# A change to a kernel

A Trainium2 kernel in Tile for eight cores. Each change is traced through the code before it is run; then its result is given, and at the end why.

## The inputs

From the reference program:

~~~python
kernel_name = 'mk_adaln_d1_jaxref_r4_3fd88b'
_drawn_inputs = setup_float32
def setup_float32(seed: int=0):
    np.random.seed(seed)
    _w = jnp.asarray
    def _L0_attn_setup():
        import jax, jax.numpy as jnp
        import numpy as np
        D_MODEL = 256
        NHEAD = 16
        D_K = D_MODEL // NHEAD
        MAX_REL = 256
        key = jax.random.key(0)
        ks = jax.random.split(key, 6)
        B, S = (4, 512)
        s = 1.0 / np.sqrt(D_MODEL)
        x = jax.random.normal(ks[0], (B, S, D_MODEL), dtype=jnp.float32)
        W_qkv = jax.random.normal(ks[1], (D_MODEL, 3 * D_MODEL), dtype=jnp.float32) * s
        b_qkv = jnp.zeros((3 * D_MODEL,), dtype=jnp.float32)
        W_out = jax.random.normal(ks[2], (D_MODEL, D_MODEL), dtype=jnp.float32) * s
        b_out = jnp.zeros((D_MODEL,), dtype=jnp.float32)
        rel_bias = jax.random.normal(ks[3], (2 * MAX_REL + 1, NHEAD), dtype=jnp.float32) * 0.02
        return {'x': x, 'W_qkv': W_qkv, 'b_qkv': b_qkv, 'W_out': W_out, 'b_out': b_out, 'rel_bias': rel_bias}
    _L0_attn_in = _L0_attn_setup()
    def _L0_ffn_setup():
        import jax, jax.numpy as jnp
        import numpy as np
        B, S, H, E, K, I = (4, 512, 256, 8, 2, 1024)
        GATE_EPS = 1e-06
        LN_EPS = 1e-05
        key = jax.random.key(0)
        k0, k1, k2, k3 = jax.random.split(key, 4)
        x = jax.random.normal(k0, (B, S, H), jnp.float32)
        gate_w = jax.random.normal(k1, (E, H), jnp.float32) * np.float32(np.sqrt(2.0 / (H + E)))
        expert_bias = jnp.zeros((E,), jnp.float32)
        w_up = jax.random.normal(k2, (E, I, H), jnp.float32) * np.float32(np.sqrt(2.0 / (H + I)))
        w_down = jax.random.normal(k3, (E, H, I), jnp.float32) * np.float32(np.sqrt(2.0 / (H + I)))
        return {'x': x, 'gate_w': gate_w, 'expert_bias': expert_bias, 'w_up': w_up, 'w_down': w_down}
    _L0_ffn_in = _L0_ffn_setup()
    _L0_c = _w((lambda *s: np.random.randn(*s).astype(np.float32) * 0.05)(8, 256))
    _L0_wmod = _w((lambda *s: np.random.randn(*s).astype(np.float32) * 0.05)(256, 6 * 256) * 256 ** (-0.5))
    _d = {'L0_attn_x': _L0_attn_in['x'], 'L0_attn_W_qkv': _L0_attn_in['W_qkv'], 'L0_attn_b_qkv': _L0_attn_in['b_qkv'], 'L0_attn_W_out': _L0_attn_in['W_out'], 'L0_attn_b_out': _L0_attn_in['b_out'], 'L0_attn_rel_bias': _L0_attn_in['rel_bias'], 'L0_ffn_gate_w': _L0_ffn_in['gate_w'], 'L0_ffn_expert_bias': _L0_ffn_in['expert_bias'], 'L0_ffn_w_up': _L0_ffn_in['w_up'], 'L0_ffn_w_down': _L0_ffn_in['w_down'], 'L0_c': _L0_c, 'L0_wmod': _L0_wmod}
    _x0 = _d['L0_attn_x']
    _d['L0_attn_x'] = jax.random.normal(jax.random.fold_in(jax.random.key(0), 1), (8, 512, 256), dtype=_x0.dtype)
    del _x0
    return _d
def setup_float32(seed=0):
    import zlib
    import numpy as np
    out = dict(_drawn_inputs(seed))
    spreads = {'L0_attn_b_qkv': (0.0, 0.1), 'L0_attn_b_out': (0.0, 0.1), 'L0_ffn_expert_bias': (0.0, 0.1)}
    factors = {'L0_attn_rel_bias': 62.397}
    for name, (base, spread) in spreads.items():
        noise = np.random.default_rng([zlib.crc32(name.encode()), seed]).standard_normal(out[name].shape)
        drawn = base * np.exp(spread * noise) if base else spread * noise
        out[name] = jnp.asarray(drawn.astype(out[name].dtype))
    for name, factor in factors.items():
        out[name] = (out[name] * factor).astype(out[name].dtype)
    return out
def setup_inputs():
    return {k: jnp.asarray(v).astype(jnp.bfloat16) for k, v in setup_float32(0).items()}
~~~

## The kernel

This version passes the check below. Parts that the changes do not touch are left out, as marked.

~~~python
import concourse.bass as bass
import concourse.tile as tile
from concourse import mybir
from concourse.masks import make_identity
from concourse.libnrt import PhysicalAddress, logical_to_physical_core_id
from concourse.replica_groups import get_dma_mask_from_physical
from contextlib import ExitStack
BF = mybir.dt.bfloat16
F16 = mybir.dt.float16
F32 = mybir.dt.float32
I32 = mybir.dt.int32
U32 = mybir.dt.uint32
ALU = mybir.AluOpType
ACT = mybir.ActivationFunctionType
AX = mybir.AxisListType
EN = mybir.EngineType
def input_shard_spec():
    m = ("core_a", "core_b", "hbm")
    return {"L0_attn_x": (m, None, None), "L0_c": (m, None)}
def kernel(tc, ins, outs):
    nc = tc.nc
    x_d = ins["L0_attn_x"]
    out = outs[0]
    S, D, H = 512, 256, 16
    V, G, A, P = nc.vector, nc.gpsimd, nc.scalar, nc.tensor
    with (
        tc.sbuf_pool(name="const", bufs=1) as cp,
        tc.sbuf_pool(name="work", bufs=1) as wp,
        tc.tile_pool(name="dram", bufs=1, space=bass.MemoryType.DRAM) as dp,
    ):
# ... lines 31 to 33 left out
        es2.enter_context(tc.manual_schedule(engines={EN.PE, EN.Activation, EN.DVE, EN.Pool, EN.SP}))
        rel_sb = cp.tile([128, 4, H], BF, name="rel_sb")
        x_sb = wp.tile([128, 4, D], BF, name="x_sb")
        cvec = cp.tile([128, 2], BF, name="cvec")
        wmod = cp.tile([128, 2, 1536], BF, name="wmod")
        rel_last = cp.tile([1, H], BF, name="rel_last")
        wqkv = cp.tile([128, 2, 768], BF, name="wqkv")
        bqkv = cp.tile([1, 768], BF, name="bqkv")
# ... lines 42 to 50 left out
        ident = cp.tile([128, 128], BF, name="ident")
        make_identity(nc, ident[:])
        ones = cp.tile([128, 512], BF, name="ones")
        V.memset(ones[:], 1.0)
        wqk = cp.tile([128, 2, 2, H, 32], BF, name="wqk")
        V.memset(wqk[:], 0.0)
        bqk = cp.tile([1, 2, H, 32], BF, name="bqk")
        V.memset(bqk[:], 0.0)
        epst = cp.tile([128, 1], F32, name="epst")
        V.memset(epst[:], 1e-5)
        v_sb = ap.tile([128, 4, H, 17], BF, name="v_sb")
        G.memset(v_sb[:, :, :, 16:17], 1.0)
        tri = cp.tile([128, 128], BF, name="tri")
        G.affine_select(out=tri[:], in_=ones[:, 0:128], pattern=[[1, 128]], compare_op=ALU.is_ge, fill=0.0, base=0, channel_multiplier=-1)
        bout = cp.tile([1, D], BF, name="bout")
        G.dma_start(out=bout[:], in_=ins["L0_attn_b_out"].rearrange("(o n) -> o n", o=1))
        ebias = cp.tile([8, 1], BF, name="ebias")
        G.dma_start(out=ebias[:], in_=ins["L0_ffn_expert_bias"].rearrange("(n o) -> n o", o=1))
        gate_n = cp.tile([8, D], BF, name="gate_n")
        G.dma_start(out=gate_n[:], in_=ins["L0_ffn_gate_w"][:, :])
        wout = cp.tile([128, 2, D], BF, name="wout")
        G.dma_start(out=wout[:], in_=ins["L0_attn_W_out"].rearrange("(t p) n -> p t n", p=128))
        io512 = cp.tile([128, 512], F16, name="io512")
        G.iota(io512[:], pattern=[[1, 512]], base=1, channel_multiplier=0, allow_small_or_imprecise_dtypes=True)
        io8 = cp.tile([128, 8], F32, name="io8")
        G.iota(io8[:], pattern=[[1, 8]], base=0, channel_multiplier=0, allow_small_or_imprecise_dtypes=True)
        identf = cp.tile([8, 8], F32, name="identf")
        onesf = cp.tile([8, 128], F32, name="onesf")
        G.memset(onesf[:], 1.0)
        rec = wp.tile([128, 4, 2, 2], F32, name="rec")
        for k in range(2):
            G.iota(rec[:, :, k, 0:1], pattern=[[128, 4], [1, 1]], base=1, channel_multiplier=1, allow_small_or_imprecise_dtypes=True)
        zrow = cp.tile([128, 16], F32, name="zrow")
        G.memset(zrow[:], 0.0)
        rec_d = [dp.tile([1024, 2], F32, name=f"rec_d{k}") for k in range(8)]
        ext_d = dp.tile([2, H, 1024], BF, name="ext_d")
        ext = cp.tile([H, 2, 1024], BF, name="ext")
        toep = ap.tile([128, H, 896], BF, name="toep")
        modr = cp.tile([128, 4, D], F32, name="modr")
        hT = ap.tile([128, 2, S], BF, name="hT")
        hTr = ap.tile([128, 2, S], BF, name="hTr")
        qk = ap.tile([128, 2, 4, S], BF, name="qk")
        bcol = cp.tile([128, 8], F32, name="bcol")
        xT = ap.tile([128, 2, S], BF, name="xT")
        o_nat = ap.tile([128, 4, D], BF, name="o_nat")
        oT = ap.tile([128, 2, S], BF, name="oT")
        psp = es.enter_context(tc.psum_pool(name="psS", bufs=3))
        psa = es.enter_context(tc.psum_pool(name="psA", bufs=2))
        def big(shape, dt=F32, name="big"):
            return psp.tile(shape, dt, name=name, tag="s")
        def small(shape, dt=F32, name="small"):
            return psa.tile(shape, dt, name=name, tag="a")
        pwm = small([128, 512], name="pwm")
        def warm(n):
            for _ in range(n):
                P.matmul(pwm[:], lhsT=ones[:, 0:128], rhs=ones[:], start=True, stop=True)
        warm(5)
        pe_ = big([H, 2, 512], name="pe_")
        peA, peB = pe_[:, 0, :], pe_[:, 1, :]
        pev = peA.rearrange("h (p t) -> h p t", t=4)
        P.matmul(peB[:, 0:255], lhsT=rel_sb[0:1, 0, :], rhs=ones[0:1, 0:255], start=True, stop=True)
        P.matmul(peB[:, 255:512], lhsT=rel_last[:], rhs=ones[0:1, 0:257], start=True, stop=True)
        for t in range(4):
            P.matmul(pev[:, :, t], lhsT=rel_sb[:, t, :], rhs=ident[:], start=True, stop=True)
        sc = cp.tile([128, 2], F32, name="sc")
        sch = cp.tile([128, 2], BF, name="sch")
        scl = cp.tile([128, 2], BF, name="scl")
# ... lines 118 to 120 left out
        def load_toep(h0, which=None):
            which = (0 if h0 < 4 else (h0 % 4) // 2) if which is None else which
            src = bass.AP(tensor=ext_d.tensor, offset=ext_d[which, h0:h0 + 1, 0:1].offset, ap=[[1, 128], [1024, 2], [1, 896]])
            nc.sync.dma_start(out=toep[:, h0:h0 + 2, :], in_=src)
        def rstd(mv, name):
            ln = wp.tile([128, 4], F32, name=name + "_ln")
            rs = wp.tile([128, 4], F32, name=name + "_rs")
            A.activation(ln[:], mv[:, :, 1], ACT.Ln, bias=epst[:])
            A.activation(rs[:], ln[:], ACT.Exp, scale=-0.5)
            return rs
        st1 = wp.tile([128, 4, 6], F32, name="st1")
        mv1 = wp.tile([128, 4, 2], F32, name="mv1")
# ... lines 133 to 137 left out
        A.activation(ext[:, 0, 255:767], peA, ACT.Exp)
        nc.sync.dma_start(out=ext_d[0], in_=ext[:, 0, :])
        nmr1 = wp.tile([128, 4], F32, name="nmr1")
        xn = ap.tile([128, 4, D], BF, name="xn")
        V.tensor_scalar(out=sc[:], in0=sc[:], scalar1=1.0, scalar2=None, op0=ALU.add)
        V.reciprocal(sc[:], sc[:])
        V.tensor_tensor(out=sc[:], in0=sc[:], in1=cvec[:], op=ALU.mult)
        V.tensor_copy(sch[:], sc[:])
        V.tensor_tensor(out=scl[:], in0=sc[:], in1=sch[:], op=ALU.subtract)
        V.scalar_tensor_tensor(out=nmr1[:], in0=mv1[:, :, 0], scalar=-1.0, in1=rs1[:], op0=ALU.mult, op1=ALU.mult)
# ... lines 148 to 151 left out
        modc = cp.tile([128, 2, 2, 2], F32, name="modc")
        def mod_cols(x):
            pc = small([128, 4], name="pc")
            for i in range(4):
                k = 0
                c = 6 * x + i
                for t in range(2):
                    for s_ in (sch, scl):
                        P.matmul(pc[:, i:i + 1], lhsT=wmod[:, t, c * 128:(c + 1) * 128], rhs=s_[:, t:t + 1], start=(k == 0), stop=(k == 3))
                        k += 1
            V.tensor_copy(modc[:, x], pc[:].rearrange("p (y z) -> p y z", y=2))
            V.tensor_scalar(out=modc[:, x, 1, :], in0=modc[:, x, 1, :], scalar1=1.0, scalar2=None, op0=ALU.add)
        warm(5)
        mod_cols(0)
        warm(2)
        load_toep(0)
        load_toep(2)
        nc.sync.dma_start(out=wmod[:, :, 512:1536], in_=wm_v[:, :, 512:1536])
        V.tensor_copy(wqk[:, :, :, :, 0:16], wqkv[:, :, 0:512].rearrange("p t (s h d) -> p t s h d", s=2, h=H))
        V.tensor_copy(bqk[:, :, :, 0:16], bqkv[:, 0:512].rearrange("p (s h d) -> p s h d", s=2, h=H))
        pT = [big([128, S], BF, name=f"pT{kh}") for kh in range(2)]
        for kh in range(2):
            for t in range(4):
# ... lines 175 to 177 left out
        for o_, i_ in ((hT[:, 0, :], pT[0][:]), (hTrv[:, 0], pTr[0])):
            V.tensor_scalar(out=o_, in0=i_, scalar1=modc[:, 0, 1, 0:1], scalar2=modc[:, 0, 0, 0:1], op0=ALU.mult, op1=ALU.add)
        for o_, i_ in ((hT[:, 1, :], pT[1][:]), (hTrv[:, 1], pTr[1])):
            A.activation(o_, i_, ACT.Identity, scale=modc[:, 0, 1, 1:2], bias=modc[:, 0, 0, 1:2])
        pb = small([128, 10])
        bqkf = bqk[:].rearrange("p s h d -> p (s h d)")
        for g in range(8):
            P.matmul(pb[:, g:g + 1], lhsT=bqkf[:, g * 128:(g + 1) * 128], rhs=ones[0:1, 0:1], start=True, stop=True)
        for c in range(2):
            P.matmul(pb[:, 8 + c:9 + c], lhsT=bqkv[:, 512 + c * 128:640 + c * 128], rhs=ones[0:1, 0:1], start=True, stop=True)
        V.tensor_copy(bcol[:], pb[:, 0:8])
        bvT = cp.tile([128, 2], BF, name="bvT")
        V.tensor_copy(bvT[:], pb[:, 8:10])
        wqkf = wqk[:].rearrange("p t s h d -> p t (s h d)")
        def qk_half(g, s):
            pq = small([128, S], name="pq")
            c0 = (s * 4 + g) * 128
            for kh in range(2):
                P.matmul(pq[:], lhsT=wqkf[:, kh, c0:c0 + 128], rhs=(hT, hTr)[s][:, kh, :], start=(kh == 0), stop=(kh == 1))
            if s == 0:
                V.tensor_scalar(out=qk[:, 0, g, :], in0=pq[:], scalar1=bcol[:, g:g + 1], scalar2=0.25, op0=ALU.add, op1=ALU.mult)
            else:
                V.tensor_scalar(out=qk[:, 1, g, :], in0=pq[:], scalar1=bcol[:, 4 + g:5 + g], scalar2=None, op0=ALU.add)
        def qk_first():
            pq = [big([128, S], name=f"pq{s_}") for s_ in range(2)]
            for s in range(2):
                c0 = s * 512
                for kh in range(2):
                    P.matmul(pq[s][:], lhsT=wqkf[:, kh, c0:c0 + 128], rhs=(hT, hTr)[s][:, kh, :], start=(kh == 0), stop=(kh == 1))
            V.tensor_scalar(out=qk[:, 0, 0, :], in0=pq[0][:], scalar1=bcol[:, 0:1], scalar2=0.25, op0=ALU.add, op1=ALU.mult)
            A.activation(qk[:, 1, 0, :], pq[1][:], ACT.Identity, bias=bcol[:, 4:5])
        def v_all():
            for i in range(2):
                pv = small([128, 2, D], name="pv")
                for a in range(2):
                    t = 2 * i + a
                    for kh in range(2):
                        P.matmul(pv[:, a, :], lhsT=hTr[:, kh, t * 128:(t + 1) * 128], rhs=wqkv[:, kh, 512:768], start=(kh == 0), stop=(kh == 1))
                V.tensor_copy(v_sb[:, 2 * i:2 * i + 2, :, 0:16], pv[:].rearrange("p t (h d) -> p t h d", h=H))
        scr = cp.tile([128, 2, 2, 128], BF, name="scr")
        sgn = cp.tile([128, 2, D], F32, name="sgn")
        mag = cp.tile([128, 2, D], F32, name="mag")
        woutg = cp.tile([128, 2, D], BF, name="woutg")
        boutg = cp.tile([128, D], BF, name="boutg")
        G.memset(boutg[:], 0.0)
        boutf = cp.tile([1, D], F32, name="boutf")
        gp = cp.tile([8, D], F32, name="gp")
        gs = cp.tile([8, D], F32, name="gs")
        gm = cp.tile([8, 4], F32, name="gm")
        gT = cp.tile([128, 2, 2, 8], BF, name="gT")
        GG = cp.tile([128, 2, 2, 8], BF, name="GG")
        woT = cp.tile([128, 2, D], BF, name="woT")
        boT = cp.tile([128, 2], BF, name="boT")
        bg = cp.tile([128, 2, 8], BF, name="bg")
        G.memset(bg[:], 0.0)
        cst = cp.tile([128, 8], F32, name="cst")
        cdg = cp.tile([8, 8], F32, name="cdg")
        gcb = cp.tile([128, D], F32, name="gcb")
        gsb = cp.tile([128, D], F32, name="gsb")
        def prep0():
            for t in range(2):
                V.tensor_scalar(out=scr[:, t, 0, :], in0=ones[:, 0:128], scalar1=sch[:, t:t + 1], scalar2=None, op0=ALU.mult)
                V.tensor_scalar(out=scr[:, t, 1, :], in0=ones[:, 0:128], scalar1=scl[:, t:t + 1], scalar2=None, op0=ALU.mult)
        def prep0b(q):
            pr = small([128, 512], name="pr")
            k = 0
            for t in range(2):
                for v in range(2):
                    P.matmul(pr[:], lhsT=scr[:, t, v, :], rhs=wmod[:, t, 512 + q * 512:1024 + q * 512], start=(k == 0), stop=(k == 3))
                    k += 1
            V.tensor_copy(modr[:, 2 * q:2 * q + 2, :].rearrange("p a d -> p (a d)"), pr[:])
        def prep1():
            for i, r in enumerate((0, 3)):
                G.tensor_scalar(out=sgn[:, i, :], in0=modr[:, r, :], scalar1=0.0, scalar2=2.0, op0=ALU.is_ge, op1=ALU.mult)
                G.tensor_scalar(out=sgn[:, i, :], in0=sgn[:, i, :], scalar1=-1.0, scalar2=None, op0=ALU.add)
                G.tensor_tensor(out=mag[:, i, :], in0=sgn[:, i, :], in1=modr[:, r, :], op=ALU.mult)
                G.tensor_scalar(out=mag[:, i, :], in0=mag[:, i, :], scalar1=0.25, scalar2=None, op0=ALU.max)
                G.tensor_tensor(out=modr[:, r, :], in0=mag[:, i, :], in1=sgn[:, i, :], op=ALU.mult)
                if i == 0:
                    for t in range(2):
                        G.tensor_tensor(out=woutg[:, t, :], in0=wout[:, t, :], in1=modr[:, 0, :], op=ALU.mult)
                    G.tensor_tensor(out=boutf[:], in0=bout[:], in1=modr[0:1, 0, :], op=ALU.mult)
                    G.tensor_scalar(out=modr[:, 2, :], in0=modr[:, 2, :], scalar1=1.0, scalar2=None, op0=ALU.add)
                    G.tensor_tensor(out=gp[:], in0=gate_n[:], in1=modr[0:8, 2, :], op=ALU.mult)
                    G.tensor_tensor(out=gs[:], in0=gate_n[:], in1=modr[0:8, 1, :], op=ALU.mult)
            G.tensor_tensor(out=gcb[:], in0=modr[:, 3, :], in1=modr[:, 2, :], op=ALU.mult)
            G.tensor_tensor(out=gsb[:], in0=modr[:, 3, :], in1=modr[:, 1, :], op=ALU.mult)
            for k in range(8):
                G.dma_start(out=rec_d[k].rearrange("(p j) c -> p (j c)", p=128), in_=zrow[:])
        def prep2():
            V.tensor_reduce(out=gm[:, 0:1], in_=gp[:], axis=AX.X, op=ALU.add)
            V.tensor_reduce(out=gm[:, 1:2], in_=gs[:], axis=AX.X, op=ALU.add)
            V.tensor_copy(identf[:], ident[0:8, 0:8])
            V.tensor_scalar(out=gm[:, 0:1], in0=gm[:, 0:1], scalar1=1.0 / D, scalar2=None, op0=ALU.mult)
            V.tensor_tensor(out=gm[:, 1:2], in0=gm[:, 1:2], in1=ebias[:], op=ALU.add)
        def prep2c():
            V.tensor_scalar(out=gp[:], in0=gp[:], scalar1=gm[:, 0:1], scalar2=None, op0=ALU.subtract)
            V.tensor_scalar(out=cdg[:], in0=identf[:], scalar1=gm[:, 1:2], scalar2=None, op0=ALU.mult)
        def prep2b():
            pg = small([128, 32])
            for t in range(2):
                P.transpose(pg[:, t * 8:t * 8 + 8], gp[:, t * 128:(t + 1) * 128], identf[:])
            P.matmul(pg[:, 16:24], lhsT=onesf[:], rhs=cdg[:], start=True, stop=True)
            pgv = pg[:, 0:16].rearrange("p (t e) -> p t e", t=2)
            V.tensor_copy(gT[:, :, 0, :], pgv)
            V.tensor_tensor(out=gT[:, :, 1, :], in0=pgv, in1=gT[:, :, 0, :], op=ALU.subtract)
            V.tensor_copy(cst[:], pg[:, 16:24])
        def prep3():
            pw = small([128, 2, D], BF)
            for hc in range(2):
                for cc in range(2):
                    P.transpose(pw[:, hc, cc * 128:(cc + 1) * 128], woutg[:, cc, hc * 128:(hc + 1) * 128], ident[:])
            V.tensor_copy(woT[:], pw[:])
        def prep3b():
            pbv = small([1, D], name="pbv")
            for cc in range(2):
                P.matmul(pbv[:], lhsT=bvT[:, cc:cc + 1], rhs=woutg[:, cc, :], start=(cc == 0), stop=(cc == 1))
            V.tensor_tensor(out=boutg[0:1, :], in0=boutf[:], in1=pbv[:], op=ALU.add)
        def prep4a():
            pg = small([128, 48])
# ... lines 298 to 303 left out
            for hc in range(2):
                P.matmul(pg[:, 40 + hc:41 + hc], lhsT=boutg[0:1, hc * 128:(hc + 1) * 128], rhs=ones[0:1, 0:1], start=True, stop=True)
            V.tensor_copy(boT[:], pg[:, 40:42])
            pgv = pg[:, 0:16].rearrange("p (t e) -> p t e", t=2)
            V.tensor_copy(GG[:, :, 0, :], pgv)
            V.tensor_tensor(out=GG[:, :, 1, :], in0=pgv, in1=GG[:, :, 0, :], op=ALU.subtract)
        def prep4b():
            pg = small([1, 8])
            k = 0
            for hc in range(2):
                for v in range(2):
                    P.matmul(pg[:], lhsT=boT[:, hc:hc + 1], rhs=gT[:, hc, v, :], start=(k == 0), stop=(k == 3))
                    k += 1
            V.tensor_copy(bg[0:1, 0, :], pg[:])
            V.tensor_tensor(out=bg[0:1, 1, :], in0=pg[:], in1=bg[0:1, 0, :], op=ALU.subtract)
        def prep5():
            px = small([128, 2, S], BF)
            for kh in range(2):
                for t in range(4):
                    P.transpose(px[:, kh, t * 128:(t + 1) * 128], x_sb[:, t, kh * 128:(kh + 1) * 128], ident[:])
            V.tensor_copy(xT[:], px[:])
        def o_transpose(c):
            po_ = small([128, S], BF)
            for t in range(4):
                P.transpose(po_[:, t * 128:(t + 1) * 128], o_nat[:, t, c * 128:(c + 1) * 128], ident[:])
            V.tensor_copy(oT[:, c, :], po_[:])
# ... lines 330 to 333 left out
        def unit(u):
            g, kt, k = u // 8, (u // 2) % 4, u % 2
            return g, kt, (k if u // 2 in (0, 15) else 1 - k)
        def plain(u):
            return u >= 8 and unit(u)[2] == 1
        def bias_mm(u, sp):
            g, kt, pr_ = unit(u)
            if plain(u):
                for a in range(2):
                    h = 4 * g + 2 + a
                    P.matmul(sp[:, a, :], lhsT=ident[:], rhs=toep[:, h, 384 - 128 * kt:896 - 128 * kt], start=True, stop=False)
        def score_mm(u, sp):
            g, kt, pr_ = unit(u)
            for a in range(2):
                hh = 2 * pr_ + a
                pl_, ph_ = 32 * hh, 32 * hh + 32
                P.matmul(sp[:, a, :], lhsT=qk[pl_:ph_, 1, g, kt * 128:(kt + 1) * 128], rhs=qk[pl_:ph_, 0, g, :], start=not plain(u), stop=True, tile_position=(pl_, 0))
        def scores(us):
            res = []
            for u in us:
                res.append(big([128, 2, S], name="sp"))
                if u in (18, 24, 26, 28, 30):
                    P.matmul(res[-1][:, 0, :], lhsT=ident[:], rhs=toep[:, 0, 0:512], start=True, stop=True)
                bias_mm(u, res[-1])
            for u, sp in zip(us, res):
                score_mm(u, sp)
            return res
        def softexp(u, sp):
            g, kt, pr_ = unit(u)
            ex = ap.tile([128, 2, S], BF, name="ex", bufs=6)
            if plain(u):
                A.activation(ex[:], sp[:], ACT.Exp)
            else:
                er = ap.tile([128, 2, S], BF, name="er", bufs=3)
                A.activation(er[:], sp[:], ACT.Exp)
                V.tensor_tensor(out=ex[:], in0=er[:], in1=toep[:, 4 * g + 2 * pr_:4 * g + 2 * pr_ + 2, 384 - 128 * kt:896 - 128 * kt], op=ALU.mult)
            return ex
        def av_step(u, ex):
# ... lines 372 to 375 left out
            for a in range(2):
                hh = 2 * pr_ + a
                for t in range(4):
                    first = u % 8 == 0 and a == 0 and t == 0
                    P.matmul(av[:, t, hh, :], lhsT=ex[:, a, t * 128:(t + 1) * 128], rhs=v_sb[:, kt, 4 * g + hh, :],
                             start=first, stop=(kt == 3), skip_group_check=True)
            if u == 31:
                plg_part()
            if u % 8 == 7:
                rc = rc_all[:, g]
                V.reciprocal(rc, av[:, :, :, 16])
                V.tensor_tensor(out=o_nat[:, :, g * 64:(g + 1) * 64].rearrange("p t (h d) -> p t h d", h=4), in0=av[:, :, :, 0:16],
                                in1=rc.rearrange("p t (h o) -> p t h o", o=1).to_broadcast([128, 4, 4, 16]), op=ALU.mult)
                if g == 2:
                    count_in(V, rc_all[:, 0:3].rearrange("p a b c -> p (a b c)"), 48, 128, 1e-30, 1e15, 2)
# ... lines 391 to 394 left out
        flag_i = wp.tile([1, 1], I32, name="flag_i")
        rc_all = ap.tile([128, 4, 4, 4], F32, name="rc_all")
        okr = ap.tile([128, 4], BF, name="okr")
        G.memset(okr[:], 0.0)
        def count_in(E, src, n, p, lo, hi, col):
            okt = ap.tile([128, 64], F32, name="okt", bufs=2)
            okp = ap.tile([128, 64], F32, name="okp", bufs=2)
            E.tensor_scalar(out=okt[0:p, 0:n], in0=src, scalar1=lo, scalar2=None, op0=ALU.is_ge)
            V.scalar_tensor_tensor(out=okp[0:p, 0:n], in0=src, scalar=hi, in1=okt[0:p, 0:n], op0=ALU.is_le, op1=ALU.mult)
            with nc.allow_low_precision("counts up to 64"):
                V.tensor_reduce(out=okr[0:p, col:col + 1], in_=okp[0:p, 0:n], axis=AX.X, op=ALU.add)
        def plg_part():
            nonlocal plg
            if plg is None:
                plg = small([128, 4, 8], name="plg")
            for t in range(4):
                for v in range(2):
                    for kh in range(2):
                        P.matmul(plg[:, t, :], lhsT=xT[:, kh, t * 128:(t + 1) * 128], rhs=gT[:, kh, v, :], start=(t == 0 and v == 0 and kh == 0), stop=False, skip_group_check=True)
                    P.matmul(plg[:, t, :], lhsT=oT[:, 0, t * 128:(t + 1) * 128], rhs=GG[:, 0, v, :], start=False, stop=False, skip_group_check=True)
                    P.matmul(plg[:, t, :], lhsT=ones[:, 0:128], rhs=bg[:, v, :], start=False, stop=False, skip_group_check=True)
        def po_part(i):
            po[i] = big([128, 2, D], name=f"po{i}")
            for a in range(2):
                t = 2 * i + a
                P.matmul(po[i][:, a, :], lhsT=ident[:], rhs=x_sb[:, t, :], start=(a == 0), stop=False, skip_group_check=True)
                P.matmul(po[i][:, a, :], lhsT=ones[:, 0:128], rhs=boutg[:], start=False, stop=False, skip_group_check=True)
                P.matmul(po[i][:, a, :], lhsT=oT[:, 0, t * 128:(t + 1) * 128], rhs=woutg[:, 0, :], start=False, stop=False, skip_group_check=True)
        qk_first()
        V.tensor_copy(ext[:, 1, 0:255], peB[:, 0:255])
        V.tensor_copy(ext[:, 1, 767:1024], peB[:, 255:512])
        V.tensor_copy(ext[:, 1, 255:767], peA)
        nc.sync.dma_start(out=ext_d[1], in_=ext[:, 1, :])
        for h0 in range(4, 16, 2):
            load_toep(h0)
        wup = wp.tile([128, 8, 2, 1024], BF, name="wup")
        wdn = wp.tile([128, 8, 8, D], BF, name="wdn")
        for e in range(8):
            nc.sync.dma_start_transpose(out=wup[:, e], in_=ins["L0_ffn_w_up"][e])
            nc.sync.dma_start_transpose(out=wdn[:, e], in_=ins["L0_ffn_w_down"][e])
        count_in(V, rel_sb[:].rearrange("p t h -> p (t h)"), 64, 128, -30.0, 30.0, 0)
        count_in(V, rel_last[:], 16, 1, -30.0, 30.0, 1)
# ... lines 437 to 454 left out
        st2 = wp.tile([128, 4, 6], F32, name="st2")
        mv2 = wp.tile([128, 4, 2], F32, name="mv2")
        ln2 = wp.tile([128, 4], F32, name="ln2")
        rs2 = wp.tile([128, 4], F32, name="rs2")
        plgs = wp.tile([128, 4, 8], F32, name="plgs")
        x1 = wp.tile([128, 4, D], F32, name="x1")
        nmr = wp.tile([128, 4], F32, name="nmr")
        lg = wp.tile([128, 4, 8], F32, name="lg")
        mx = wp.tile([128, 4, 8], F32, name="mx")
        ix = wp.tile([128, 4, 8], U32, name="ix")
        m12 = wp.tile([128, 2, 4, 8], F32, name="m12")
        M = wp.tile([128, 4, 8], BF, name="M")
        zb = wp.tile([128, 4, D], BF, name="zb")
        el = wp.tile([128, 4, 8], F32, name="el")
        cnt = wp.tile([128, 8], F32, name="cnt")
        offi = wp.tile([128, 8], F32, name="offi")
        off0 = wp.tile([128, 8], F32, name="off0")
        reg_i = wp.tile([1, 16], I32, name="reg_i")
        rk = wp.tile([128, 4, 8], F32, name="rk")
        Pm = [None] * 8
        def build_P(e):
            if Pm[e] is None:
                Pm[e] = wp.tile([128, 4, 512], BF, name="Pm", bufs=2)
            for t in range(4):
                V.tensor_scalar(out=Pm[e][:, t, :], in0=io512[:], scalar1=rk[:, t, e:e + 1], scalar2=None, op0=ALU.is_equal)
        def out_proj():
            for t in range(4):
                P.matmul(po[t // 2][:, t % 2, :], lhsT=oT[:, 1, t * 128:(t + 1) * 128], rhs=woutg[:, 1, :], start=False, stop=True, skip_group_check=True)
            for t in range(4):
                for v in range(2):
                    P.matmul(plg[:, t, :], lhsT=oT[:, 1, t * 128:(t + 1) * 128], rhs=GG[:, 1, v, :], start=False, stop=(v == 1), skip_group_check=True)
        def stats(load_flag=None):
            A.copy(x1[:, 2:4, :], po[1][:])
            for t in range(2):
                V.bn_stats(out=st2[:, t, :], in_=po[t // 2][:, t % 2, :])
            V.tensor_copy(plgs[:], plg[:])
            for t in range(2, 4):
                V.bn_stats(out=st2[:, t, :], in_=po[t // 2][:, t % 2, :])
            A.copy(x1[:, 0:2, :], po[0][:])
            for t in range(4):
                V.bn_aggr(out=mv2[:, t, :], in_=st2[:, t, :])
            if load_flag is not None:
                load_flag()
            A.activation(ln2[:], mv2[:, :, 1], ACT.Ln, bias=epst[:])
            A.activation(rs2[:], ln2[:], ACT.Exp, scale=-0.5)
        def route():
            V.scalar_tensor_tensor(out=nmr[:], in0=mv2[:, :, 0], scalar=-1.0, in1=rs2[:], op0=ALU.mult, op1=ALU.mult)
            for t in range(4):
                A.activation(zb[:, t, :], x1[:, t, :], ACT.Identity, scale=rs2[:, t:t + 1], bias=nmr[:, t:t + 1])
            rsb = rs2[:].rearrange("p (t o) -> p t o", o=1).to_broadcast([128, 4, 8])
            V.tensor_tensor(out=lg[:], in0=plgs[:], in1=rsb, op=ALU.mult)
            V.tensor_tensor(out=lg[:], in0=lg[:], in1=cst[:].rearrange("p (o e) -> p o e", o=1).to_broadcast([128, 4, 8]), op=ALU.add)
            for t in range(4):
                V.max(out=mx[:, t, :], in_=lg[:, t, :])
            for t in range(4):
                V.max_index(out=ix[:, t, :], in_max=mx[:, t, :], in_values=lg[:, t, :])
            iob = io8[:].rearrange("p (o e) -> p o e", o=1).to_broadcast([128, 4, 8])
            for k in range(2):
                V.tensor_tensor(out=m12[:, k], in0=iob, in1=ix[:, :, k:k + 1].to_broadcast([128, 4, 8]), op=ALU.is_equal)
            V.tensor_tensor(out=M[:], in0=m12[:, 0], in1=m12[:, 1], op=ALU.add)
            V.tensor_tensor(out=el[:], in0=lg[:], in1=mx[:, :, 0:1].to_broadcast([128, 4, 8]), op=ALU.subtract)
            prk = small([128, 5, 8], name="prk")
            P.matmul(prk[:, 0:4, :], lhsT=tri[:], rhs=M[:], start=True, stop=False, skip_group_check=True)
            for t in range(4):
                rb = M[:, t:t + 1, :].to_broadcast([128, 4 - t, 8])
                P.matmul(prk[:, t + 1:5, :], lhsT=ones[:, 0:128], rhs=rb, start=False, stop=(t == 3), skip_group_check=True)
            V.tensor_scalar(out=reg_i[:, 0:8], in0=prk[0:1, 4, :], scalar1=1.0, scalar2=None, op0=ALU.max)
            V.tensor_tensor(out=rk[:], in0=prk[:, 0:4, :], in1=M[:], op=ALU.mult)
            V.tensor_copy(cnt[:], prk[:, 4, :])
            build_P(0)
        def safe_attention():
            nm = ap.tile([128, 4], F32, name="nm", bufs=2)
            sm = ap.tile([128, 4], F32, name="sm", bufs=2)
            for h0 in range(0, 16, 2):
                load_toep(h0, 1)
            for h in range(H):
                g, pl_ = h // 4, 32 * (h % 4)
                fe = ap.tile([128, 4, S], BF, name="fe")
                sps_ = []
                for i in range(2):
                    sp = big([128, 2, S], name="fs")
                    for a in range(2):
                        qt = 2 * i + a
                        for kt in range(4):
                            x0 = 384 + 128 * (qt - kt)
                            P.matmul(sp[:, a, kt * 128:(kt + 1) * 128], lhsT=ident[:], rhs=toep[:, h, x0:x0 + 128], start=(kt == 0), stop=False, skip_group_check=True)
                        P.matmul(sp[:, a, :], lhsT=qk[pl_:pl_ + 32, 0, g, qt * 128:(qt + 1) * 128], rhs=qk[pl_:pl_ + 32, 1, g, :], start=False, stop=True, tile_position=(pl_, 0), skip_group_check=True)
                    V.tensor_reduce(out=nm[:, 2 * i:2 * i + 2], in_=sp[:], axis=AX.X, op=ALU.max)
                    sps_.append(sp)
                V.tensor_scalar(out=nm[:], in0=nm[:], scalar1=-1.0, scalar2=None, op0=ALU.mult)
                for qt in range(4):
                    A.activation(fe[:, qt, :], sps_[qt // 2][:, qt % 2, :], ACT.Exp, bias=nm[:, qt:qt + 1], accum_out=sm[:, qt:qt + 1])
                pt = big([128, 4, S], BF, name="ft")
                for qt in range(4):
                    for kt in range(4):
                        P.transpose(pt[:, qt, kt * 128:(kt + 1) * 128], fe[:, qt, kt * 128:(kt + 1) * 128], ident[:])
                ft = ap.tile([128, 4, S], BF, name="ftt")
                V.tensor_copy(ft[:], pt[:])
                pa = big([128, 4, 16], name="fa")
                for qt in range(4):
                    for kt in range(4):
                        P.matmul(pa[:, qt, :], lhsT=ft[:, qt, kt * 128:(kt + 1) * 128], rhs=v_sb[:, kt, h, 0:16], start=(qt == 0 and kt == 0), stop=(kt == 3), skip_group_check=True)
                V.reciprocal(sm[:], sm[:])
                V.tensor_tensor(out=o_nat[:, :, h * 16:(h + 1) * 16], in0=pa[:], in1=sm[:].rearrange("p (t o) -> p t o", o=1).to_broadcast([128, 4, 16]), op=ALU.mult)
        count_in(V, rc_all[:, 3].rearrange("p b c -> p (b c)"), 16, 128, 1e-30, 1e15, 3)
        o_transpose(1)
        pf = small([1, 4], name="pf")
        P.matmul(pf[:], lhsT=ones[:, 0:1], rhs=okr[:], start=True, stop=True)
        with nc.allow_low_precision("counts"):
            V.tensor_reduce(out=flag_i[:], in_=pf[:], axis=AX.X, op=ALU.add)
        out_proj()
        fls = []
        stats(lambda: fls.append(nc.values_load_multi_w_load_instructions(flag_i[0:1, 0:1], min_val=0, max_val=16400, skip_runtime_bounds_check_because="a count of at most 16400 entries")[1][0]))
        fl = fls[0]
        with tc.If(fl < 16400):
            safe_attention()
            o_transpose(0)
            o_transpose(1)
            po_part(0)
            po_part(1)
            plg_part()
            out_proj()
            stats()
        route()
        zs = wp.tile([128, 4], F32, name="zs")
        wsum = wp.tile([128, 4], F32, name="wsum")
        pos = wp.tile([128, 4, 8], F32, name="pos")
        pk = wp.tile([128, 2, 4, 8], F32, name="pk")
        pk2 = wp.tile([128, 2, 4, 8], F32, name="pk2")
        posf = wp.tile([128, 2, 4], F32, name="posf")
        posu = wp.tile([128, 2, 4], U32, name="posu")
        A.activation(el[:], el[:], ACT.Exp)
        A.preload_act_table_set("gelu_and_others")
        es.close()
        mp = es.enter_context(tc.sbuf_pool(name="moe", bufs=1, reuse_waits="tile"))
        psh, ash1, ash2 = [], [], []
        def load_counts(e0, e1):
            _, n = nc.values_load_multi_w_load_instructions(reg_i[0:1, e0:e1], engines=[EN.PE, EN.Activation], min_val=1, max_val=512,
                                                            skip_runtime_bounds_check_because="counts over 512 tokens")
            for e in range(e0, e1):
                psh.append(P.shape_register(e))
                P.move_shape([psh[e]], [[(1, n[e - e0])]])
                ash1.append(A.shape_register(2 * e))
                ash2.append(A.shape_register(2 * e + 1))
                A.move_shape([ash1[e], ash2[e]], [[(1, n[e - e0])], [(1, n[e - e0]), (512, 2)]])
        load_counts(0, 1)
        V.tensor_tensor_scan(out=offi[:], data0=cnt[:], data1=cnt[:], initial=0.0, op0=ALU.add, op1=ALU.bypass)
        V.tensor_tensor(out=off0[:], in0=offi[:], in1=cnt[:], op=ALU.subtract)
        V.tensor_copy(reg_i[:, 8:16], off0[0:1, :])
        build_P(1)
        _, oreg = nc.values_load_multi_w_load_instructions(reg_i[0:1, 8:16], engines=[EN.DVE], min_val=0, max_val=1024, skip_runtime_bounds_check_because="sums of counts over 1024 slots")
        V.tensor_tensor(out=pos[:], in0=rk[:], in1=off0[:].rearrange("p (o e) -> p o e", o=1).to_broadcast([128, 4, 8]), op=ALU.add)
        for k in range(2):
            V.tensor_tensor(out=pk[:, k], in0=pos[:], in1=m12[:, k], op=ALU.mult)
            V.tensor_tensor(out=pk2[:, k], in0=el[:], in1=m12[:, k], op=ALU.mult)
        V.tensor_reduce(out=posf[:], in_=pk[:], axis=AX.X, op=ALU.add)
        V.tensor_scalar(out=posu[:], in0=posf[:], scalar1=-1.0, scalar2=None, op0=ALU.add)
        V.tensor_reduce(out=zs[:], in_=el[:], axis=AX.X, op=ALU.add)
        V.tensor_reduce(out=rec[:, :, :, 1].rearrange("p t k -> p k t"), in_=pk2[:], axis=AX.X, op=ALU.add)
        V.tensor_reduce(out=wsum[:], in_=rec[:, :, :, 1], axis=AX.X, op=ALU.add)
        V.scalar_tensor_tensor(out=wsum[:], in0=zs[:], scalar=1e-6, in1=wsum[:], op0=ALU.mult, op1=ALU.add)
        V.reciprocal(wsum[:], wsum[:])
        V.tensor_tensor(out=rec[:, :, :, 1], in0=rec[:, :, :, 1], in1=wsum[:].rearrange("p (t o) -> p t o", o=1).to_broadcast([128, 4, 2]), op=ALU.mult)
        recs = mp.tile([128, 8, 8, 2], F32, name="recs")
        for k in range(2):
            for t in range(4):
                d = rec_d[4 * k + t]
                G.indirect_dma_start(out=d[:, :], out_offset=bass.IndirectOffsetOnAxis(ap=posu[:, k, t:t + 1], axis=0), in_=rec[:, t, k, :], in_offset=None)
        for j in range(8):
            nc.sync.dma_start(out=recs[:, j], in_=rec_d[j].rearrange("(b p) c -> p b c", p=128))
        yT = mp.tile([128, 2, 1536], BF, name="yT")
        C = mp.tile([128, 8, 512], BF, name="C")
        recv_ = mp.tile([128, 8, 2], F32, name="recv_")
        base = mp.tile([128, 4, D], F32, name="base")
        zf = mp.tile([128, D], F32, name="zf", bufs=2)
        with tc.psum_pool(name="psu", bufs=2) as psu, tc.psum_pool(name="psx", bufs=1) as psx:
            pyT = [psx.tile([128, 512], F32, name=f"pyT{c}") for c in range(2)]
            for c in range(2):
                V.memset(pyT[c][:], 0.0)
            def gather(e, xg, half):
                for t in range(4):
                    P.matmul(xg[half][:].shape_from_register(psh[e]), lhsT=zb[:, t, half * 128:(half + 1) * 128],
                             rhs=Pm[e][:, t, :].shape_from_register(psh[e]), start=(t == 0), stop=(t == 3))
            def xg_out(e, xg, c):
                xs = mp.tile([128, 512], BF, name=f"xs{c}", bufs=2)
                A.activation(xs[:].shape_from_register(ash1[e]), xg[c][:].shape_from_register(ash1[e]), ACT.Identity,
                             scale=modc[:, 1, 1, c:c + 1], bias=modc[:, 1, 0, c:c + 1])
                return xs
            def down(e, hm, q):
                c, ih = q // 2, q % 2
                for ic in range(4 * ih, 4 * ih + 4):
                    P.matmul(pyT[c][:].shape_from_register(psh[e]), lhsT=wdn[:, e, ic, c * 128:(c + 1) * 128],
                             rhs=hm[:, ic, :].shape_from_register(psh[e]), start=(ic == 0), stop=(ic == 7))
            def y_out(e, c, eng=None):
                if eng is A:
                    A.copy(yT[:, c, bass.ds(oregA, 512)], pyT[c][:])
                else:
                    V.tensor_copy(yT[:, c, bass.ds(oreg[e], 512)], pyT[c][:])
            def base_step(t):
                G.tensor_scalar(out=zf[:], in0=x1[:, t, :], scalar1=mv2[:, t, 0:1], scalar2=rs2[:, t:t + 1], op0=ALU.subtract, op1=ALU.mult)
                G.tensor_tensor(out=zf[:], in0=zf[:], in1=gcb[:], op=ALU.mult)
                G.tensor_tensor(out=zf[:], in0=zf[:], in1=gsb[:], op=ALU.add)
                G.tensor_tensor(out=base[:, t, :], in0=zf[:], in1=x1[:, t, :], op=ALU.add)
            xg = [psx.tile([128, 512], F32, name=f"xg{c}") for c in range(2)]
            gather(0, xg, 0)
# ... lines 660 to 663 left out
            for e in range(8):
                hm = mp.tile([128, 8, 512], BF, name="hm", bufs=2)
                xs_next = []
                if e + 1 < 8:
                    xg = [psx.tile([128, 512], F32, name=f"xg{c}") for c in range(2)]
                for j in range(4):
                    pu = psu.tile([128, 2, 512], F32, name="pu")
                    for a in range(2):
                        ic = 2 * j + a
                        for kh in range(2):
                            P.matmul(pu[:, a, :].shape_from_register(psh[e]), lhsT=wup[:, e, kh, ic * 128:(ic + 1) * 128],
                                     rhs=xs[kh][:].shape_from_register(psh[e]), start=(kh == 0), stop=(kh == 1))
                    A.activation(hm[:, 2 * j:2 * j + 2, :].shape_from_register(ash2[e]), pu[:].shape_from_register(ash2[e]), ACT.Gelu)
                    if e + 1 < 8 and j < 2:
                        gather(e + 1, xg, j)
                    if e + 1 < 8 and j in (1, 2):
                        xs_next.append(xg_out(e + 1, xg, j - 1))
                    if j == 1 and e + 2 < 8:
                        build_P(e + 2)
                    if j == 2 and e + 2 < 8:
                        load_counts(e + 2, e + 3)
                    if j == 2 and e == 6:
                        oregA = nc.values_load_multi_w_load_instructions(reg_i[0:1, 15:16], engines=[EN.Activation], min_val=0, max_val=1024,
                                                                         skip_runtime_bounds_check_because="a sum of counts over 1024 slots")[1][0]
                    if hprev is not None:
                        down(e - 1, hprev, j)
                        if j == 1:
                            y_out(e - 1, 0)
                        if j == 3:
                            y_out(e - 1, 1)
                if e < 4:
                    base_step(e)
                if e >= 4:
                    if e == 4:
                        V.tensor_reduce(out=recv_[:], in_=recs[:].rearrange("p j b c -> p b c j"), axis=AX.X, op=ALU.add)
                    for b in {4: (0, 1), 5: (2, 3, 4), 6: (5, 6, 7), 7: ()}[e]:
                        V.tensor_scalar(out=C[:, b, :], in0=io512[:], scalar1=recv_[:, b, 0:1], scalar2=recv_[:, b, 1:2], op0=ALU.is_equal, op1=ALU.mult)
                hprev, xs = hm, xs_next
            def to_slots(b0, pt):
                for b in range(2):
                    for c in range(2):
                        P.transpose(pt[:, b, c * 128:(c + 1) * 128], yT[:, c, (b0 + b) * 128:(b0 + b + 1) * 128], ident[:])
            y = mp.tile([128, 8, D], BF, name="y")
            A.preload_act_table_set("natural_log_exp_and_others")
            pts = [psx.tile([128, 2, D], BF, name=f"pt{i}", tag=f"xg{i}") for i in range(2)]
# ... lines 709 to 718 left out
        mine = [mp.tile([128, D], BF, name=f"mine{t}") for t in range(4)]
        st3 = wp.tile([128, 4, 6], F32, name="st3")
        mv3 = wp.tile([128, 4, 2], F32, name="mv3")
        ln3 = wp.tile([128, 4], F32, name="ln3")
        rs3 = wp.tile([128, 4], F32, name="rs3")
        with tc.psum_pool(name="pst", bufs=2) as pst, tc.psum_pool(name="psc", bufs=1) as psc:
            for i in range(2, 4):
                pt = pst.tile([128, 2, D], BF, name="pt")
# ... lines 727 to 733 left out
            def combine(t):
                pas[t] = psc.tile([128, D], F32, name=f"pa{t}")
                for b in range(8):
                    P.matmul(pas[t][:], lhsT=C[:, b, t * 128:(t + 1) * 128], rhs=y[:, b, :], start=(b == 0), stop=(b == 7))
            def finish_tile(t):
                V.scalar_tensor_tensor(out=mine[t][:], in0=tmps[t][:], scalar=rs3[:, t:t + 1], in1=base[:, t, :], op0=ALU.mult, op1=ALU.add)
            for t in range(4):
                combine(t)
# ... lines 742 to 747 left out
                tmps[t] = mp.tile([128, D], F32, name="tmp", bufs=2)
# ... lines 749 to 753 left out
        every = [mp.tile([128, 7, D], BF, name=f"every{t}") for t in range(4)]
        def store(t, r, n, src):
            nc.sync.dma_start(out=out[r:r + n, t * 128:(t + 1) * 128, :].rearrange("r p d -> p r d"), in_=src)
        with tc.collective(replica_groups=[list(range(8))], shared_outs=[e_[:] for e_ in every], sems=4) as cc:
            for arm in tc.SwitchCoreId([EN.Pool, EN.SP]):
                rank = arm.logical % 8
                chip = [logical_to_physical_core_id(arm.logical - rank + r, arm.node_id_4) for r in range(8)]
# ... lines 761 to 778 left out
~~~

## The check

Each version is built for the chip and then run in the instruction-level simulator with its race detector on. The run must end, and the outputs must be finite and agree with the reference within bounds. A version can fail by a data race, a semaphore race, a deadlock, NaN or inf, wrong values, a read of memory that it has not written, or a refusal by the build. The simulator fills memory that was never written with NaN and refuses most reads of bytes that still belong to an earlier tile. Tile gives a tile its slot at its first write; tiles of one tag take their slots in the order in which the code first writes them, while other ready work may be reordered; a deadlock over slots is found when the kernel is built.

## Change 1, to the kernel above

~~~diff
--- before.py
+++ after.py
@@ -518,6 +518,7 @@
             for t in range(4):
                 rb = M[:, t:t + 1, :].to_broadcast([128, 4 - t, 8])
                 P.matmul(prk[:, t + 1:5, :], lhsT=ones[:, 0:128], rhs=rb, start=False, stop=(t == 3), skip_group_check=True)
+            warm_k(5, 256)
             V.tensor_scalar(out=reg_i[:, 0:8], in0=prk[0:1, 4, :], scalar1=1.0, scalar2=None, op0=ALU.max)
             V.tensor_tensor(out=rk[:], in0=prk[:, 0:4, :], in1=M[:], op=ALU.mult)
             V.tensor_copy(cnt[:], prk[:, 4, :])
@@ -566,6 +567,11 @@
         fls = []
         stats(lambda: fls.append(nc.values_load_multi_w_load_instructions(flag_i[0:1, 0:1], min_val=0, max_val=16400, skip_runtime_bounds_check_because="a count of at most 16400 entries")[1][0]))
         fl = fls[0]
+        pwk = big([128, 512], name="pwk")
+        def warm_k(n, w=512):
+            for _ in range(n):
+                P.matmul(pwk[:, 0:w], lhsT=ones[:, 0:128], rhs=ones[:, 0:w], start=True, stop=True)
+        warm_k(8)
         with tc.If(fl < 16400):
             safe_attention()
             o_transpose(0)
@@ -602,26 +608,29 @@
         V.tensor_tensor(out=off0[:], in0=offi[:], in1=cnt[:], op=ALU.subtract)
         V.tensor_copy(reg_i[:, 8:16], off0[0:1, :])
         build_P(1)
-        _, oreg = nc.values_load_multi_w_load_instructions(reg_i[0:1, 8:16], engines=[EN.DVE], min_val=0, max_val=1024, skip_runtime_bounds_check_because="sums of counts over 1024 slots")
-        V.tensor_tensor(out=pos[:], in0=rk[:], in1=off0[:].rearrange("p (o e) -> p o e", o=1).to_broadcast([128, 4, 8]), op=ALU.add)
-        for k in range(2):
-            V.tensor_tensor(out=pk[:, k], in0=pos[:], in1=m12[:, k], op=ALU.mult)
-            V.tensor_tensor(out=pk2[:, k], in0=el[:], in1=m12[:, k], op=ALU.mult)
-        V.tensor_reduce(out=posf[:], in_=pk[:], axis=AX.X, op=ALU.add)
-        V.tensor_scalar(out=posu[:], in0=posf[:], scalar1=-1.0, scalar2=None, op0=ALU.add)
-        V.tensor_reduce(out=zs[:], in_=el[:], axis=AX.X, op=ALU.add)
-        V.tensor_reduce(out=rec[:, :, :, 1].rearrange("p t k -> p k t"), in_=pk2[:], axis=AX.X, op=ALU.add)
-        V.tensor_reduce(out=wsum[:], in_=rec[:, :, :, 1], axis=AX.X, op=ALU.add)
-        V.scalar_tensor_tensor(out=wsum[:], in0=zs[:], scalar=1e-6, in1=wsum[:], op0=ALU.mult, op1=ALU.add)
-        V.reciprocal(wsum[:], wsum[:])
-        V.tensor_tensor(out=rec[:, :, :, 1], in0=rec[:, :, :, 1], in1=wsum[:].rearrange("p (t o) -> p t o", o=1).to_broadcast([128, 4, 2]), op=ALU.mult)
         recs = mp.tile([128, 8, 8, 2], F32, name="recs")
-        for k in range(2):
-            for t in range(4):
-                d = rec_d[4 * k + t]
-                G.indirect_dma_start(out=d[:, :], out_offset=bass.IndirectOffsetOnAxis(ap=posu[:, k, t:t + 1], axis=0), in_=rec[:, t, k, :], in_offset=None)
-        for j in range(8):
-            nc.sync.dma_start(out=recs[:, j], in_=rec_d[j].rearrange("(b p) c -> p b c", p=128))
+        oreg = []
+        def records():
+            _, regs = nc.values_load_multi_w_load_instructions(reg_i[0:1, 8:16], engines=[EN.DVE], min_val=0, max_val=1024, skip_runtime_bounds_check_because="sums of counts over 1024 slots")
+            oreg.extend(regs)
+            V.tensor_tensor(out=pos[:], in0=rk[:], in1=off0[:].rearrange("p (o e) -> p o e", o=1).to_broadcast([128, 4, 8]), op=ALU.add)
+            for k in range(2):
+                V.tensor_tensor(out=pk[:, k], in0=pos[:], in1=m12[:, k], op=ALU.mult)
+                V.tensor_tensor(out=pk2[:, k], in0=el[:], in1=m12[:, k], op=ALU.mult)
+            V.tensor_reduce(out=posf[:], in_=pk[:], axis=AX.X, op=ALU.add)
+            V.tensor_scalar(out=posu[:], in0=posf[:], scalar1=-1.0, scalar2=None, op0=ALU.add)
+            V.tensor_reduce(out=zs[:], in_=el[:], axis=AX.X, op=ALU.add)
+            V.tensor_reduce(out=rec[:, :, :, 1].rearrange("p t k -> p k t"), in_=pk2[:], axis=AX.X, op=ALU.add)
+            V.tensor_reduce(out=wsum[:], in_=rec[:, :, :, 1], axis=AX.X, op=ALU.add)
+            V.scalar_tensor_tensor(out=wsum[:], in0=zs[:], scalar=1e-6, in1=wsum[:], op0=ALU.mult, op1=ALU.add)
+            V.reciprocal(wsum[:], wsum[:])
+            V.tensor_tensor(out=rec[:, :, :, 1], in0=rec[:, :, :, 1], in1=wsum[:].rearrange("p (t o) -> p t o", o=1).to_broadcast([128, 4, 2]), op=ALU.mult)
+            for k in range(2):
+                for t in range(4):
+                    d = rec_d[4 * k + t]
+                    G.indirect_dma_start(out=d[:, :], out_offset=bass.IndirectOffsetOnAxis(ap=posu[:, k, t:t + 1], axis=0), in_=rec[:, t, k, :], in_offset=None)
+            for j in range(8):
+                nc.sync.dma_start(out=recs[:, j], in_=rec_d[j].rearrange("(b p) c -> p b c", p=128))
         yT = mp.tile([128, 2, 1536], BF, name="yT")
         C = mp.tile([128, 8, 512], BF, name="C")
         recv_ = mp.tile([128, 8, 2], F32, name="recv_")
@@ -680,6 +689,8 @@
                         xs_next.append(xg_out(e + 1, xg, j - 1))
                     if j == 1 and e + 2 < 8:
                         build_P(e + 2)
+                        if e == 0:
+                            records()
                     if j == 2 and e + 2 < 8:
                         load_counts(e + 2, e + 3)
                     if j == 2 and e == 6:
~~~

### Trace

1. The hunks, in diff order.
   - Hunk 1: `warm_k(5, 256)` enters `route()`, after the `prk` matmuls and before the three V reads of `prk`. It touches PE and the PSUM tile `pwk`.
   - Hunk 2: after `fl = fls[0]` come `pwk = big([128, 512])` (tag "s" of `psS`, 3 slots), the function `warm_k`, and `warm_k(8)` before `tc.If`.
   - Hunk 3: the DVE load of `reg_i[0:1, 8:16]`, the chain `pos` to `rec`, eight indirect DMAs and eight `recs` loads move into `records()`. `oreg` becomes a list filled by `extend`.
   - Hunk 4: `records()` is called at e = 0, j = 1, after `build_P(2)`.

2. Names. `route` is defined above `warm_k`, but it is called after the `tc.If`, and `warm_k` and `pwk` are bound before it. `records` assigns only `_`, `regs`, `k`, `t`, `d` and `j`, all local. It mutates `oreg` without rebinding it, so no `nonlocal` is needed. `y_out` reads `oreg[e]` through its closure at call time. The load's second result was already indexed per element (`oreg[e]`, `n[e - e0]`), so `extend` gives eight entries in the same order.

3. Legality of the warm matmuls. `lhsT=ones[:, 0:128]` and `rhs=ones[:, 0:w]` are BF in SBUF, written by `V.memset(ones[:], 1.0)`. The output is 512 or 256 fp32 columns, which is 2048 or 1024 bytes and fits one bank. Each has `start=True, stop=True`. The Trainium skill's PSUM page says such a first matmul clears the written bits over the whole bank and the quadrants written. Could that spoil another group? Only if another live tile shares the bank. An "s" slot holds `[128, 2, 512]` F32, 4096 bytes or two banks. Three slots take six banks and `psA` takes two, which makes eight. `prk`, `plg` and `pf` are in `psA`; `po[0]` and `po[1]` have their own "s" slots. `pwk` shares with none of them.

4. Is a slot free at `warm_k(8)`? The printed holders of "s" at that time are `po[0]` and `po[1]`. The 32 score tiles end with `softexp`'s `A.activation` reads. `av_step` is partly left out, and so are lines 437 to 454, so other holders cannot be listed in full. At worst `pwk` takes the third slot. Both `po` tiles are last read in `stats` (`A.copy(x1...)`, `V.bn_stats`), which is traced before `warm_k(8)`. Even a wait for them points backwards in program order.

5. The branch body is the serious question, because `pwk` is written before the `tc.If` and again in `route()` after it. It therefore holds one slot through the whole body and leaves two. Does `safe_attention` need three at once?
   - Head 0: `fs` for i = 0 and for i = 1 take the two slots. Their last readers are `V.tensor_reduce(out=nm...)` and the four `A.activation(fe[:, qt, :], ...)`. None of these needs a later "s" tile.
   - `ft` is first written by the transposes, which need `fe` and so follow those activations. One `fs` slot is free by then.
   - `fa` takes the other slot. `ft` is read by `V.tensor_copy(ft[:], pt[:])`, and `fa` by the `o_nat` multiply.
   - Head 1: its first `fs` can take the slot of `ft`. Its second waits for the `o_nat` multiply of head 0. That multiply needs `fa` and `sm`, both already issued.
   - Head 7 and head 15 repeat this. Then `po_part(0)` and `po_part(1)` take the two slots. `plg_part` writes the existing `plg` because it is not None, and `out_proj` and `stats` allocate nothing in "s".
   The peak is two, plus `pwk`, which equals 3.

6. That count assumes that a new tile takes any free slot. Under strict rotation the third tile of the body could land on `pwk`'s slot, whose release comes only after the branch, and that would be a deadlock. Which is it? The scheduler allocates from a pool of free slots. The printed kernel also bears on it: tag "a" has two slots, and `plg` is held from unit 31 or earlier until the second `stats()`. Meanwhile `o_transpose(1)`, `pf`, `o_transpose(0)` and `o_transpose(1)` again each take a tile of that tag. Under rotation every second one would demand `plg`'s slot while `plg` was still to be used. Those allocations work only if the one free slot is reused repeatedly, which is what `pwk` requires of "s".

7. Both branch outcomes reach `route()`. With the branch skipped, `pwk` is simply rewritten, PE after PE. The `po` rebinding inside the body is a Python matter; nothing after the `tc.If` reads `po`. PE's load of the flag is issued inside `stats`, before `warm_k(8)`, and matmuls do not touch that register.

8. Hunk 1 again. `prk` gets its last write at t = 3 with `stop=True`; five 256-column matmuls then go elsewhere. The V reads of `prk` depend on `prk`'s writers, and the TensorE page has matmuls start and complete in program order. A wait covering the extra five would cost time only. At `es.close()` the PSUM banks pass to `psu` and `psx`. `V.memset(pyT[c][:], 0.0)` may fall on `pwk`'s banks. That is a V write after a PE write, and it needs a cross-engine wait. `pwk`'s release depends on all its accessors, the last five matmuls included, and the semaphores are generated from that. No collision is left open.

9. Hunk 3, sources after the move.
   - `reg_i[:, 8:16]` is written by `V.tensor_copy(reg_i[:, 8:16], off0[0:1, :])`, which stays ahead. The later `load_counts` calls only read `reg_i`.
   - `off0`, `rk`, `m12`, `el` and `io8` are in `wp` or `cp` with one buffer and are not rewritten between the old and new places. `build_P(2)` reads `rk`.
   - `el` gets its Exp before `A.preload_act_table_set("gelu_and_others")`, outside `records`, so the table switch does not reach it.
   - `rec[:, :, k, 0:1]` comes from the early iota.
   - `rec_d` is zeroed in `prep1`'s printed DMAs, long before the scatter.

10. Consumers of the moved values. `oreg` is first read in `y_out(e - 1, 0)` at e = 1, j = 1. At e = 0 the guard `hprev is not None` decides; the setting of `hprev` is in lines 660 to 663, left out. Even if it were set, `down(-1, ...)` would be meaningless in the passing code too, and the call to `records()` precedes that block within j = 1. Trips e = 1 and e = 6 therefore read `oreg[0]` and `oreg[5]`, both filled. `recs` is first read at e = 4 by `V.tensor_reduce(out=recv_[:], in_=recs[:]...)`, with all eight parts loaded by calls traced at e = 0. `C` is used only in `combine`.

11. Can the new place close a cycle? In V order: the `pyT` memsets, `build_P(2)`, then `records`. `build_P(2)` takes `Pm[0]`'s slot (bufs 2), freed by `gather(0, ...)`, issued before the loop in its printed part. `records` on V waits only for earlier values. The G scatters wait for `posu` and `rec`, and the SP loads wait for the scatters. `base_step(0)` follows on G and needs only `x1`, `mv2`, `rs2`, `gcb` and `gsb`. Nothing on PE or ACT at e = 0 to 3 waits for `recs`. The DMA page says that a DMA reading what an earlier one wrote needs the first's completion semaphore. `rec_d[j]` is a tracked tile written by one scatter and read whole by one load, so the dependency is by tile as before.

12. Space in `mp`: `recs` keeps its `tile()` call and its size of 8·8·2·4 = 512 bytes per partition. Only its first write is later. `reuse_waits="tile"` ties that write to the old tenants of those bytes, whose accesses are all earlier. SBUF growth is nil.

13. Weighing. No certain fault was found. The riskiest new access is `warm_k(5, 256)` in `route()`, because it keeps `pwk` alive over the branch and leaves `safe_attention` two "s" slots. The line that closes it is `sps_.append(sp)` with i in `range(2)`: two tiles at once, with `ft` written only after both are read. The moved `oreg` is filled one trip before its first use. The forecast is that the version passes, with a small remainder for a slot deadlock found at build.

Verdict before the run: it passes the check (chance of passing: 86 in 100).

### Result

The version deadlocked.

~~~text
concourse.bass_interp.DeadlockException: Deadlock detected!
Tile fs_1154 (needed by I-1142, BassTileConditionalBlock from kernel.py::575) is waiting for a slot of tag 's' of pool 'psS' (bufs=3); only 1 of that tag's slots is held (by pwk_1133), but this control-flow block can't start until as many are free as its body uses.
If the tiles on a line above must be live at the same time, raise bufs= for their tag or give some of them another tag.
Core 0, ins I-2324, InstTensorScalarPtr from kernel.py::501 deadlocked waiting for instruction I-2320, InstBNStatsAggregate from kernel.py::495 to complete in instruction I-2324
Core 0, ins I-2324, InstTensorScalarPtr from kernel.py::501 deadlocked waiting for instruction I-2321, InstBNStatsAggregate from kernel.py::495 to complete in instruction I-2324
Core 0, ins I-2324, InstTensorScalarPtr from kernel.py::501 deadlocked waiting for instruction I-2323, InstActivation from kernel.py::499 to complete in instruction I-2324
Core 0, ins I-2324, InstTensorScalarPtr from kernel.py::501 deadlocked waiting for instruction I-1142, BassTileConditionalBlock from kernel.py::575 to start in instruction I-2324
Core 0, ins I-2325, InstActivation from kernel.py::503 deadlocked waiting for instruction I-2324, InstTensorScalarPtr from kernel.py::501 to complete in instruction I-2325
Core 0, ins I-2325, InstActivation from kernel.py::503 deadlocked waiting for instruction I-2317, InstTensorCopy from kernel.py::493 to complete in instruction I-2325
Core 0, ins I-2325, InstActivation from kernel.py::503 deadlocked waiting for instruction I-2323, InstActivation from kernel.py::499 to complete in instruction I-2325
Core 0, ins I-2325, InstActivat
~~~

## Trying a fix

The message says that the conditional block traced at line 575, `with tc.If(fl < 16400)`, needs a slot of tag 's' for `fs_1154`, and that `pwk_1133` holds one of the three. The block starts only when as many slots are free as its body uses. With one held, two are free, so the body needs all three. `warm_k(5, 256)` in `route()` is the last use of `pwk`, yet it comes after the block, as does line 501, which waits for the block to start. Steps 5 and 6 counted two slots on demand, but the block reserves its need before it starts. The printed message is cut at its end. A repair can end the first warm tile before the branch. A tile allocated per `warm_k` call does so and keeps both warm runs.

~~~diff
--- before.py
+++ after.py
@@ -568,6 +568,6 @@
         stats(lambda: fls.append(nc.values_load_multi_w_load_instructions(flag_i[0:1, 0:1], min_val=0, max_val=16400, skip_runtime_bounds_check_because="a count of at most 16400 entries")[1][0]))
         fl = fls[0]
-        pwk = big([128, 512], name="pwk")
         def warm_k(n, w=512):
+            pwk = big([128, 512], name="pwk")
             for _ in range(n):
                 P.matmul(pwk[:, 0:w], lhsT=ones[:, 0:128], rhs=ones[:, 0:w], start=True, stop=True)
~~~

The first `pwk` now ends with `warm_k(8)`, so all three slots can be free when the block starts. The second is first written in `route()`, after the branch, and ends before `es.close()`. No tile is added that lives across the block, and PSUM stays at eight banks. The remaining risk is a fault in the moved `records()`, which this deadlock could hide. Its order of reads and writes was recounted without finding one, so a pass is likely. Chance of passing: 90 in 100.

The patched version passed the check.

The run confirms that giving each `warm_k` call its own tile removes the deadlock, and that the rest of the change passes beside it, though no run tested `records()` alone; the patched version was not run on a chip. The patch cures the fault for the check and keeps both warm runs. It gives up only the shared tile. No other printed place needs the same repair.

## Why change 1 failed

The deciding rule comes from the message: a conditional block "can't start until as many are free as its body uses". The message prints no count for the body, but it says that only one slot was held and that this stopped the block, so two free slots were too few and the body uses all three of tag "s". Before the change no printed "s" tile spanned the branch: `po[0]` and `po[1]` are last read in the first `stats`, ahead of the `tc.If`, so their slots could be released in time.

On a chip. The build stops while the instructions are being ordered, so no program exists and nothing reaches a chip.

The trace in hindsight. Step 5 looked at the right place but closed it with "The peak is two, plus `pwk`, which equals 3." It assumed that slots are obtained one by one inside the branch. Since Tile schedules an If as one discrete unit, the printed `tc.If` called for asking what must be free at its start.

The peak of two was also not proved. Step 5 said that the `ft` transposes follow all four activations, but the first reads only `fe[:, 0, 0:128]`, written by the first activation. Both `fs` tiles can still have readers then, so `fs`, `fs` and `ft` can want three slots together.

Step 6 weighed rotation against a free pool and missed the condition at the block's start. Its comparison with `plg` does not carry over: `plg` is itself written and read inside the body and `pwk` is not. Step 13 repeated the wrong closure. The patched version passed, so this deadlock hid no second fault that the check can find.

To carry over. When a pool tile written before a `tc.If` and not used in its body is still held while the block waits to start, as one used again after it is, subtract its slot from the tag's `bufs` and check that the rest covers the slots of that tag that the body uses, because the block needs those slots before it starts. A peak that relies on reuse between tiles inside the body is an estimate, not a proof that the block can start.
